# A change to a kernel

A Trainium2 kernel in raw Bass. Each change is traced through the code before it is run; then its result is given, and at the end why.

## The inputs

The reference program's inputs, by name, type and shape:

~~~text
x: float32 [1, 4096, 512]
ctx_1024: float32 [1, 3202, 512]
g_xattn: float32 [1]
g_ffn: float32 [1]
L0_xattn_w_sim: float32 [1536]
L0_xattn_b_sim: float32 [1]
L0_xattn_W_qv: float32 [2048, 512]
L0_xattn_b_qv: float32 [512]
L0_ffn_w_router: float32 [512, 8]
L0_ffn_b_router: float32 [8]
L0_ffn_w1: float32 [8, 512, 2048]
L0_ffn_b1: float32 [8, 2048]
L0_ffn_w2: float32 [8, 2048, 512]
L0_ffn_b2: float32 [8, 512]
~~~

## The kernel

This version passes the check below. Parts that the changes do not touch are left out, as marked.

~~~python
from contextlib import ExitStack
import concourse.bass as bass
from concourse import mybir
ALU = mybir.AluOpType
ACT = mybir.ActivationFunctionType
F32 = mybir.dt.float32
F16 = mybir.dt.float16
I32 = mybir.dt.int32
U32 = mybir.dt.uint32
AX = mybir.AxisListType
RMAX = bass.bass_isa.ReduceOp.max
P = 128
# ... lines 13 to 19 left out
class Steps:
    def __init__(self, eng, sem, call, per, start=0):
        self.eng, self.sem, self.per, self.n = eng, sem, per, 0
        self.base = call * per + start
    def step(self, instruction):
        instruction.then_inc(self.sem, 1)
        self.n += 1
        assert self.n <= self.per
    def wait(self):
        self.eng.wait_ge(self.sem, self.base + self.n)
    def link(self, instruction):
        self.step(instruction)
        self.wait()
# ... lines 33 to 38 left out
def cutter(arena):
    off = [0]
    def take(shape, dtype, at=None):
# ... lines 42 to 44 left out
        words = n * (2 if dtype == F16 else 4) // 4
# ... lines 46 to 58 left out
def attention(nc, ps, arena, cst, x, ctx, w_sim, b_sim, feats, rows, hc_out):
    D = x.shape[1]
    KD = D // P
    NI, J = x.shape[0], ctx.shape[0]
    IB = 256
    NB = NI // IB
    QT = IB // P
    JT = -(-J // P)
    NP = JT // 2
    JR = J - (JT - 1) * P
    AHEAD = 5
    SLOTS = NP + AHEAD
    assert JT == 2 * NP
    take, off = cutter(arena)
    ctxT = take([2, KD, JT * P], F16)
    S = take([SLOTS, 2, IB], F32)
    at = off[0]
    ctxN = take([JT, 2, D], F16)
    raw = take([JT, D], F32, at)
    eT = take([2, 2, KD, IB], F16)
    qT = take([2, KD, IB], F16)
    prob = take([3, 2, 2, IB], F16)
# ... lines 81 to 84 left out
    R = take([IB], F32)
    wrow = take([IB], F32)
    dg = take([2, QT, P], F32)
    xs = take([QT, D], F32)
    eh = take([QT, 2, D], F16)
# ... lines 90 to 93 left out
    ch = take([2, 2, D], F16, at)
    feat = take([2, 2, KD, IB], F16)
    e32 = take([KD, IB], F32)
    w1b = take([D], F32)
# ... lines 98 to 112 left out
    ident, identf, onesf = cst["ident"], cst["identf"], cst["onesf"]
    hc, wtot, cinv_g, cscale_g = hc_out["hc"], hc_out["wtot"], hc_out["ctx_inv"], hc_out["ctx_scale"]
    psS = ps[:, 0:2, :].rearrange("p s (h i) -> p s h i", h=2)
    psA = ps[:, 2:6, 0:IB]
    psT = [ps[:, 2 + h, :].bitcast(F16).rearrange("p (c i) -> p c i", i=P) for h in range(2)]
    psE = ps[:, 6, :].bitcast(F16).rearrange("p (c i) -> p c i", i=P)
    psL = ps[:, 6, 0:IB]
    psC = ps[:, 7, :]
    with ExitStack() as st:
        def sem(name):
            return st.enter_context(nc.semaphore(name))
# ... lines 124 to 132 left out
        x_loaded, ln_step, ln_sd, ln_hi, ln_t, et_ready, et_out, q_step, q_hi = (sem(s) for s in (
            "x_loaded", "ln_step", "ln_sd", "ln_hi", "ln_t", "et_ready", "et_out", "q_step", "q_hi"))
        qk_done, scores_ready, max_done, sub_done, exp_done, hi_done, p_ready, slot_free, av_done = (
            sem(s) for s in ("qk_done", "scores_ready", "max_done", "sub_done", "exp_done",
                             "hi_done", "p_ready", "slot_free", "av_done"))
        merge_done, mT_done, dg_step, mb_done, mb_ready, lsum_done, acc_step = (sem(s) for s in (
            "merge_done", "mT_done", "dg_step", "mb_done", "mb_ready", "lsum_done", "acc_step"))
# ... lines 140 to 144 left out
        LK = 5 * QT + 2
        QK = QT * (KD + 2)
        ACK, HK, EK, DK = KD + 1, 5, 2 * KD, 2 * QT + 2
        @block.sync
        def _(sp):
            def load_x(b):
                sp.dma_start(xs, x[bass.ds(b * IB, IB), :].rearrange("(q p) d -> p q d", p=P))\
                    .then_inc(x_loaded, 16)
            def store_e(b):
                sp.wait_ge(et_ready, QT * b + QT)
# ... lines 155 to 157 left out
                sp.wait_ge(et_out, 16 * b + 16)
            def store_f(c):
                sp.wait_ge(f_lo, KD * c + KD)
                sp.dma_start(feats[bass.ds(c, 1), :, 1:3, :].rearrange("o p f c -> (o p) (f c)"),
                             feat.rearrange("p f s k i -> p (f s k i)")).then_inc(f_out, 16)
# ... lines 163 to 174 stand in the diff
                                .then_inc(const_loaded, 16)
                    sp.dma_start(w1b, w_sim[0:D].partition_broadcast(P)).then_inc(const_loaded, 16)
                    sp.dma_start(bs, b_sim.partition_broadcast(P)).then_inc(const_loaded, 16)
            sp.wait_ge(tail_zero, 1)
            sp.dma_start(raw[0:JR, JT - 1, :], ctx[(JT - 1) * P:J, :]).then_inc(tail_loaded, 16)
# ... lines 180 to 182 left out
            for b in range(2):
                sp.wait_ge(ln_step, LK * (b + 1))
                load_x(b + 1)
                store_e(b)
            with sp.Fori(2, NB - 1) as b:
                sp.wait_ge(ln_step, LK * (b + 1))
                load_x(b + 1)
                store_e(b)
                store_f(b - 2)
            store_f(NB - 3)
            store_e(NB - 1)
            store_f(NB - 2)
            store_f(NB - 1)
            sp.wait_ge(rows_blank, 16)
        @block.gpsimd
        def _(pool):
            pool.memset(raw[:, JT - 1, :], 0.0).then_inc(tail_zero, 1)
            pool.memset(onesf, 1.0).then_inc(made, 1)
# ... lines 201 to 206 left out
            pool.iota(blank[:, D:D + 1].bitcast(U32), pattern=[[0, 1]], base=NI, channel_multiplier=0)\
# ... lines 208 to 216 left out
        def _(dve):
            def norm_stats(b):
                s = Steps(dve, ln_step, b, LK)
# ... lines 220 to 226 left out
            def norm(b):
                s = Steps(dve, ln_step, b, LK)
                s.n = 2 * QT
                dve.wait_ge(ln_sd, b + 1)
                s.link(dve.reciprocal(rs, sd))
                for q in range(QT):
                    s.step(dve.tensor_scalar(xs[:, q, :], xs[:, q, :], mv[:, q, 0:1], rs[:, q:q + 1],
                                             ALU.subtract, ALU.mult))
            def norm_lo(b):
                s = Steps(dve, ln_step, b, LK)
                s.n = 3 * QT + 1
                for q in range(QT):
                    dve.wait_ge(ln_hi, QT * b + q + 1)
                    s.step(dve.tensor_tensor(eh[:, q, 1, :], xs[:, q, :], eh[:, q, 0, :], ALU.subtract))
# ... lines 241 to 246 left out
            def query(b, q):
                s = Steps(dve, q_step, b, QK)
                s.n = q * (KD + 2)
                et = eT[:, bass.ds(b % 2, 1)].rearrange("p o s k i -> p (o s) k i")[:, :, :, q * P:(q + 1) * P]
                dve.wait_ge(et_ready, QT * b + q + 1)
                if q:
                    s.wait()
                s.link(dve.tensor_tensor(es, et[:, 0], et[:, 1], ALU.add))
# ... lines 255 to 260 stand in the diff
            def scale_of(s, sc, p2, m):
                s.link(dve.tensor_scalar(p2.bitcast(I32), m.bitcast(I32), EXPONENT, None, ALU.bitwise_and))
                s.link(dve.tensor_scalar(sc.bitcast(I32), p2.bitcast(I32), -1, float((254 + TOP) << 23),
                                         ALU.mult, ALU.add))
            def running_max(b, t):
                n = b * NP + t
                dve.wait_ge(scores_ready, n + 3)
                if t == 0:
                    dve.tensor_copy(M, slot_of(n)).then_inc(max_done, 1)
                else:
                    dve.wait_ge(max_done, n)
                    dve.tensor_tensor(M, M, slot_of(n), ALU.max).then_inc(max_done, 1)
# ... lines 273 to 291 left out
            def low_and_sum(a, first):
                dve.wait_ge(hi_done, a + 1)
                pr = prob[:, bass.ds(a % 3, 1)].rearrange("p o s h i -> p (o s) h i")
                dve.scalar_tensor_tensor(out=pr[:, 1], in0=slot_of(a), scalar=P_SCALE, in1=pr[:, 0],
                                         op0=ALU.mult, op1=ALU.subtract).then_inc(p_ready, 1)
                if first:
                    dve.tensor_copy(L, slot_of(a)).then_inc(slot_free, 1)
# ... lines 299 to 307 stand in the diff
                                         AX.X, ALU.max))
                s.link(dve.tensor_tensor(m2[:, 1, :], m2[:, 0, :], ew[:, bass.ds(c * QT, QT)], ALU.add))
                for n in range(2):
                    for q in range(QT):
                        s.step(dve.tensor_scalar(dg[:, n, q, :], identf, m2[:, n, q:q + 1], None, ALU.mult))
            def take_acc(c):
                s = Steps(dve, acc_step, c, ACK)
                dve.wait_ge(lsum_done, c + 1)
                s.link(dve.reciprocal(R, psL))
                dve.wait_ge(av_done, NP * (c + 1) + 3)
# ... lines 318 to 334 left out
            def pool_top(c):
                s = Steps(dve, hc_step, c, HK)
# ... lines 337 to 339 left out
            def pool_part(c, k):
                s = Steps(dve, e_step, c, EK)
                s.n = 2 * k
                et = eT[:, bass.ds(c % 2, 1)].rearrange("p o s k i -> p (o s) k i")
                if k:
                    s.wait()
                s.link(dve.tensor_tensor(e32[:, k, :], et[:, 0, k, :], et[:, 1, k, :], ALU.add))
                if k == 0:
                    dve.wait_ge(hc_w, 2 * c + 2)
                s.step(dve.tensor_tensor_reduce(out=Mc, in0=e32[:, k, :], in1=wrow, scale=1.0, scalar=0.0,
                                                op0=ALU.mult, op1=ALU.add, accum_out=hcp[:, k:k + 1]))
            def pool_update(c):
                s = Steps(dve, hc_step, c, HK)
                s.n = 3
                dve.wait_ge(e_step, EK * (c + 1))
                dve.tensor_copy(top, new)
                s.step(dve.scalar_tensor_tensor(out=hc, in0=hc, scalar=rr[:, 0:1], in1=hcp,
                                                op0=ALU.mult, op1=ALU.add))
# ... lines 358 to 371 stand in the diff
                    running_max(b, 1)
                low_and_sum(a0, True)
                pool_top(b - 1)
                if not last:
                    for t in range(2, AHEAD):
                        running_max(b, t)
                for t in range(NP):
                    if t + 1 < NP:
# ... lines 380 to 404 stand in the diff
            dve.memset(wtot, 0.0).then_inc(setup, 1)
            dve.wait_ge(made, 9)
            dve.tensor_copy(ident, identf).then_inc(setup, 1)
            dve.wait_ge(const_loaded, 64)
            dve.tensor_reduce(wmx, wcol, AX.X, ALU.max, apply_absolute_value=True).then_inc(setup, 1)
            norm_stats(0)
            s = Steps(dve, setup, 0, 11)
# ... lines 412 to 419 left out
            norm(0)
            norm_lo(0)
            for g in range(GROUPS):
                dve.wait_ge(ctx_loaded[g], 16)
                dve.tensor_reduce(cmax[:, g * GT:(g + 1) * GT], raw[:, g * GT:(g + 1) * GT, :], AX.X, ALU.max,
                                  apply_absolute_value=True)
# ... lines 426 to 431 stand in the diff
            dve.wait_ge(setup, 12)
            s = Steps(dve, g_step, 0, 7)
            s.step(dve.tensor_reduce(gmax, cmax, AX.X, ALU.max))
            dve.wait_ge(g_all, 1)
# ... lines 436 to 441 left out
            for t in range(NP):
                if t + 1 < NP:
                    split_pair(t + 1)
                if t >= 1:
                    running_max(0, t - 1)
                if t == 1:
                    norm_stats(1)
                if t == 3:
                    norm(1)
                if t == 4:
                    norm_lo(1)
# ... lines 453 to 458 stand in the diff
            iteration(NB - 1, norms=False)
            iteration(NB, last=True, norms=False)
            take_acc(NB - 1)
            for k in range(KD):
                products(NB - 1, k)
                lows(NB - 1, k)
        @block.scalar
        def _(act):
# ... lines 467 to 474 left out
            def turned(t):
                act.wait_ge(ct_done, 2 * t + 3)
                act.copy(ctxT[:, :, :, 2 * t * P:(2 * t + 1) * P],
                         psT[0].rearrange("p (s k) i -> p s k i", s=2)).then_inc(ct_act, 1)
            def norm_sd(b):
                act.wait_ge(ln_step, LK * b + 2 * QT)
                act.activation(sd, mv[:, :, 1], ACT.Sqrt, bias=lneps[:, 0:1], scale=1 / LN_SCALE ** 2)\
                   .then_inc(ln_sd, 1)
            def norm_hi(b):
# ... lines 484 to 497 stand in the diff
                act.wait_ge(q_step, QK * b + (KD + 2) * q + KD + 1)
                act.copy(qT[:, 0, :, q * P:(q + 1) * P], es).then_inc(q_hi, 1)
            def scores(b, t):
                n = b * NP + t
                act.wait_ge(qk_done, n + 1)
                act.wait_ge(slot_free, n + 1)
                slot = S[:, bass.ds(n % SLOTS, 1)].rearrange("p o h i -> p (o h) i")
                bank = psS[:, bass.ds(n % 2, 1)].rearrange("p o h i -> p (o h) i")
                if t < NP - 1:
                    act.activation(slot, bank, ACT.Identity, bias=zero[:, 0:1], scale=sinv[:, 0:1])\
                       .then_inc(scores_ready, 1)
                else:
                    act.activation(slot[:, 0, :], bank[:, 0, :], ACT.Identity, bias=zero[:, 0:1], scale=sinv[:, 0:1])
                    act.activation(slot[:, 1, :], bank[:, 1, :], ACT.Identity, bias=pad[:, 0:1], scale=sinv[:, 0:1])\
                       .then_inc(scores_ready, 1)
# ... lines 513 to 520 left out
            def high_hq(c, k):
                if k == 0:
                    act.wait_ge(acc_step, ACK * (c + 1))
                    act.wait_ge(f_out, 16 * (c + 1))
                act.copy(feat[:, 0, 0, k, :], hq[:, k, :]).then_inc(f_hi, 1)
            def high_eh(c, k):
                act.wait_ge(f_eh, KD * c + k + 1)
# ... lines 528 to 537 stand in the diff
                probabilities(a0 + 1)
                if not last:
                    for t in range(2, AHEAD):
                        scores(b, t)
                act.wait_ge(hc_step, HK * (b - 1) + 3)
                act.activation(rr, top, ACT.Exp, bias=neg[:, 0:1]).then_inc(hc_w, 1)
                act.activation(wrow, Mb[:, 1, :], ACT.Exp, bias=neg[:, 0:1], accum_out=ws).then_inc(hc_w, 1)
# ... lines 545 to 569 stand in the diff
            split_pair(0)
            for t in range(NP):
                if t + 1 < NP:
                    split_pair(t + 1)
                turned(t)
                if t >= 1:
                    scores(0, t - 1)
                if t == 2:
# ... lines 578 to 585 stand in the diff
            iteration(1, first=True)
            with act.Fori(2, NB - 1) as b:
                iteration(b)
            iteration(NB - 1, norms=False)
            iteration(NB, last=True, norms=False)
            for k in range(KD):
                high_hq(NB - 1, k)
# ... lines 593 to 607 stand in the diff
                    if t:
                        pe.wait_ge((ct_act, ct_dve)[h], t)
                    for s in range(2):
                        for k in range(KD):
                            mm = pe.transpose(psT[h][:, s * KD + k, :], ch[:, h, s, k * P:(k + 1) * P], ident)
                    mm.then_inc(ct_done, 1)
            def scores(b, t):
                n = b * NP + t
                pe.wait_ge(scores_ready, n + 1)
                for h in range(2):
                    out = psS[:, bass.ds(n % 2, 1), h, :].rearrange("p o i -> p (o i)")
                    for k in range(KD):
                        for s, r in ((0, 0), (0, 1), (1, 0)):
                            mm = pe.matmul(out, ctxT[:, s, k, (2 * t + h) * P:(2 * t + h + 1) * P], qT[:, r, k, :],
                                           start=(k == 0 and s + r == 0), stop=(k == KD - 1 and s == 1))
                mm.then_inc(qk_done, 1)
            def products(b, t):
                a = (b - 1) * NP + t
                pe.wait_ge(p_ready, a + 1)
                for h in range(2):
                    for k in range(KD):
                        for s, r in ((0, 0), (0, 1), (1, 0)):
                            mm = pe.matmul(
                                psA[:, k, :], ctxN[:, 2 * t + h, s, k * P:(k + 1) * P],
                                prob[:, bass.ds(a % 3, 1), r, h, :].rearrange("p o i -> p (o i)"),
                                start=(t + h + s + r == 0), stop=(t == NP - 1 and h == 1 and s == 1))
                mm.then_inc(av_done, 1)
            def sums(c):
                pe.wait_ge(slot_free, SLOTS + NP * (c + 1))
# ... lines 637 to 656 stand in the diff
                    pe.wait_ge(acc_step, ACK * (b - 1))
                if first:
                    pe.wait_ge(c_kept, JT)
                for t in range(NP):
# ... lines 661 to 672 stand in the diff
                    turn_ctx(t + 1)
                pe.wait_ge(ct_act, t + 1)
                pe.wait_ge(ct_dve, t + 1)
# ... lines 676 to 683 stand in the diff
            iteration(NB - 1, norms=False)
            iteration(NB, last=True, norms=False)
            sums(NB - 1)
def merge_and_route(nc, ps, arena, cst, x, w_qv, b_qv, g_x, g_f, w_r, b_r, feats, rows, x1_out, hc_in):
    D = x.shape[1]
    KD = D // P
    NI = x.shape[0]
    IB = 256
    NB, QT = NI // IB, IB // P
# ... lines 693 to 695 left out
    FT = 3 * KD
# ... lines 697 to 699 left out
    Wt = take([FT, 2, D], F16)
    ft = [take([3, 2, KD, IB], F16) for _ in range(2)]
    W = take([4 * KD, D], F32)
    x2 = [take([QT, D], F32) for _ in range(2)]
    xn = take([QT, D], F32)
    row = [take([QT, ROW], F32) for _ in range(2)]
    halves = [r.bitcast(F16) for r in row]
    xT = take([QT, 2, KD, P], F16)
    bqb, brb = take([D], F32), take([E], F32)
    wr, wrs = take([KD, E], F32), take([KD, 2, E], F16)
# ... lines 710 to 712 left out
    cY, cR, tx, tf, rw = (take([1], F32) for _ in range(5))
# ... lines 714 to 724 left out
    mask = take([QT, E], F16)
    count = take([E], F32)
    base, pos, ohp = take([QT, E], F32), take([QT, E], F32), take([2, QT, E], F32)
    pk, kp, dst, away = (take([2, QT], F32) for _ in range(4))
    dsti = [take([2, QT], U32) for _ in range(2)]
    wk, wsum, wi = take([2, QT], F32), take([QT], F32), take([QT], F32)
    tri, ones = take([P], F16), take([P], F16)
# ... lines 732 to 739 stand in the diff
        def sem(name):
            return st.enter_context(nc.semaphore(name))
        w_loaded, p_loaded, made, mx_done, mx_all, prep, w_hi, w_lo, t_done = (sem(s) for s in (
            "w_loaded", "p_loaded", "made2", "mx_done", "mx_all", "prep", "w_hi", "w_lo", "t_done"))
        f_loaded = [sem("f_loaded_0"), sem("f_loaded_1")]
        x_loaded = [sem("x2_loaded_0"), sem("x2_loaded_1")]
        x_stored = [sem("x1_stored_0"), sem("x1_stored_1")]
        y_done, y_step, sd_done, hi_done, turned, xt_ready, logits, e_done, r_step, counted = (sem(s) for s in (
            "y_done", "y_step", "sd_done", "row_hi", "turned", "xt_ready", "logits", "e_done", "r_step",
# ... lines 749 to 752 left out
        YK = 2 * QT + 2 * QT + 1 + 2 * QT
# ... lines 754 to 756 left out
        def _(sp):
# ... lines 758 to 763 left out
            def load(b, v):
                sp.dma_start(ft[v].rearrange("p f s k i -> p (f s k i)"),
                             feats[bass.ds(b, 1)].rearrange("o p f c -> (o p) (f c)")).then_inc(f_loaded[v], 16)
                sp.dma_start(x2[v], x[bass.ds(b * IB, IB), :].rearrange("(q p) d -> p q d", p=P))\
                    .then_inc(x_loaded[v], 16)
            def store(b, v, n):
                sp.wait_ge(y_step, YK * b + 2 * QT)
                apart(sp, sp_passed)
                sp.dma_start(x1_out[bass.ds(b * IB, IB), :].rearrange("(q p) d -> p q d", p=P), x2[v])\
# ... lines 773 to 777 left out
            with sp.Fori(0, NB // 2 - 1) as n:
                for v in range(2):
                    store(2 * n + v, v, n)
                    sp.wait_ge(y_step, YK * (2 * n + v + 1))
                    apart(sp, sp_passed)
                    sp.wait_ge(y_done, QT * (2 * n + v + 1))
                    load(2 * n + v + 2, v)
            for v in range(2):
                store(NB - 2 + v, v, NB // 2 - 1)
        @block.gpsimd
        def _(pool):
# ... lines 789 to 800 left out
            with pool.Fori(0, NB // 2) as n:
# ... lines 802 to 812 left out
        @block.vector
        def _(dve):
            def y_part(b, v, q):
                s = Steps(dve, y_step, b, YK)
# ... lines 817 to 823 stand in the diff
                s.n = 2 * QT
                s.wait()
                for q in range(QT):
                    s.step(dve.bn_stats(stats[:, q, :], x2[v][:, q, :]))
# ... lines 828 to 833 left out
                for q in range(QT):
                    s.step(dve.tensor_scalar(xn[:, q, :], x2[v][:, q, :], mv[:, q, 0:1], rs[:, q:q + 1],
                                             ALU.subtract, ALU.mult))
                for q in range(QT):
                    dve.wait_ge(hi_done, QT * b + q + 1)
                    s.step(dve.tensor_tensor(halves[v][:, q, D:2 * D], xn[:, q, :], halves[v][:, q, 0:D], ALU.subtract))
                assert s.n == YK
            def route_1(c):
                s = Steps(dve, r_step, c, RK)
# ... lines 843 to 864 left out
            def route_2(c, v, n):
                s = Steps(dve, r_step, c, RK)
# ... lines 867 to 888 left out
                info = row[v][:, :, D:D + 4]
# ... lines 890 to 902 left out
            s = Steps(dve, prep, 0, 40)
# ... lines 904 to 930 left out
            s.step(dve.tensor_scalar(cY, up2, tx[:, 0:1], 2.0 ** -TOP, ALU.mult, ALU.mult))
# ... lines 932 to 936 left out
            for v in range(2):
                s.step(dve.memset(row[v][:, :, D:D + 4], 0.0))
            ready = s.n
            s.wait()
            for k in range(FT):
                dve.wait_ge(w_hi, k + 1)
                dve.scalar_tensor_tensor(out=Wt[:, k, 1, :], in0=W[:, k, :], scalar=sc3[:, k // KD:k // KD + 1],
                                         in1=Wt[:, k, 0, :], op0=ALU.mult, op1=ALU.subtract).then_inc(w_lo, 1)
            def body(b, v, n, routed=True):
                dve.wait_ge(x_loaded[v], 16 * (n + 1))
                y_part(b, v, 0)
                if routed:
                    route_1(b - 1)
                y_part(b, v, 1)
                norm_part(b, v, n)
                if routed:
                    route_2(b - 1, 1 - v, n if v else n - 1)
            body(0, 0, 0, routed=False)
            body(1, 1, 0)
            with dve.Fori(1, NB // 2) as n:
                body(2 * n, 0, n)
                body(2 * n + 1, 1, n)
            route_1(NB - 1)
            route_2(NB - 1, 1, NB // 2 - 1)
        @block.scalar
        def _(act):
# ... lines 963 to 965 left out
            for k in range(FT):
                if k == 0:
                    act.wait_ge(prep, 17 + KD)
                act.mul(Wt[:, k, 0, :], W[:, k, :], sc3[:, k // KD:k // KD + 1]).then_inc(w_hi, 1)
            def body(b, v, n, routed=True):
                if routed:
# ... lines 972 to 978 stand in the diff
                act.activation(sd, mv[:, :, 1], ACT.Sqrt, bias=lneps[:, 0:1], scale=1 / LN_SCALE ** 2)\
                   .then_inc(sd_done, 1)
                act.wait_ge(row_free[v], n + 1)
                for q in range(QT):
                    act.wait_ge(y_step, YK * b + 4 * QT + 2 + q)
                    act.copy(halves[v][:, q, 0:D], xn[:, q, :]).then_inc(hi_done, 1)
# ... lines 985 to 991 stand in the diff
            body(0, 0, 0, routed=False)
            body(1, 1, 0)
            with act.Fori(1, NB // 2) as n:
                body(2 * n, 0, n)
                body(2 * n + 1, 1, n)
# ... lines 997 to 1024 stand in the diff
                                           start=(k + s + r == 0), stop=(k == KD - 1 and s == 1))
                mm.then_inc(logits, 1)
            def counts(c):
# ... lines 1028 to 1048 stand in the diff
    KD, KF = D // P, F // P
    CAP = rows.shape[0] // E
    ST = CAP // P
    HALF = CAP // 2
    ROW = rows.shape[1]
# ... lines 1054 to 1056 left out
    hT = take([KF, 2, CAP], F16)
    XT = take([2, KD, CAP], F16)
    Xr = take([ST, ROW], F32)
    Xh = Xr.bitcast(F16)
    h32 = [take([CAP], F32) for _ in range(2)]
    w1s = take([2, KD * F], F16)
    raw = take([KD * F], F32)
    w2s = take([2, KF * D], F16)
    b2b = take([D], F32)
    o32 = [take([D], F32) for _ in range(2)]
    oa = [take([D], F32) for _ in range(2)]
# ... lines 1068 to 1073 left out
    ident, identf = cst["ident"], cst["identf"]
    psH = ps[:, 0:4, 0:HALF].rearrange("p (v h) i -> p v h i", h=2)
    psO = ps[:, 4:6, :]
    psX = ps[:, 6, :].bitcast(F16).rearrange("p (c i) -> p c i", i=P)
    psB = ps[:, 7, 0:P]
    with ExitStack() as st:
        def sem(name):
            return st.enter_context(nc.semaphore(name))
# ... lines 1082 to 1084 left out
        x_loaded, x_turned, xt_ready, a_step = (sem(s) for s in ("rows_loaded", "x_turned", "xt3_ready", "a_step"))
# ... lines 1086 to 1092 left out
        def _(sp):
            def load_w(u, e, second):
                for c in range(4):
                    if second:
                        src = w2[bass.ds(e, 1), c * (F // 4):(c + 1) * (F // 4), :]\
                            .rearrange("o (j p) d -> p (o j) d", p=P)
                        dst = raw.rearrange("p (j d) -> p j d", d=D)[:, c * (KF // 4):(c + 1) * (KF // 4), :]
# ... lines 1100 to 1156 left out
        def _(dve):
            def max_part(u, c, second):
                dve.wait_ge(raw_loaded[c], 16 * (u + 1))
                n = KD * F // 4
                s = Steps(dve, mx_step, u, 5)
# ... lines 1162 to 1167 left out
            def scales(u, second):
                s = Steps(dve, s_step, u, SK)
# ... lines 1170 to 1178 left out
                else:
                    s.step(dve.tensor_scalar(s1.bitcast(I32), wp2.bitcast(I32), -1, float((254 + TOP) << 23),
                                             ALU.mult, ALU.add))
                    s.link(dve.scalar_tensor_tensor(out=hb, in0=mw, scalar=float(D), in1=mb, op0=ALU.mult,
# ... lines 1183 to 1194 left out
            def weights_of(e):
                s = Steps(dve, a_step, e, AK)
                info = Xr[:, :, D:D + 4]
# ... lines 1198 to 1203 left out
            def keep_weights(e):
                s = Steps(dve, a_step, e, AK)
# ... lines 1206 to 1260 left out
        def _(act):
# ... lines 1262 to 1267 left out
            def turned(e, t):
                act.wait_ge(x_turned, ST * e + t + 1)
                act.copy(XT[:, :, :, t * P:(t + 1) * P], psX.rearrange("p (s k) i -> p s k i", s=2))\
                   .then_inc(xt_ready, 1)
# ... lines 1272 to 1308 left out
        def _(pe):
            def turn(e, t):
                if t:
                    pe.wait_ge(xt_ready, ST * e + t)
                else:
                    pe.wait_ge(x_loaded, 16 * (e + 1))
                for s in range(2):
                    for k in range(KD):
                        mm = pe.transpose(psX[:, s * KD + k, :], Xh[:, t, s * D + k * P:s * D + (k + 1) * P], ident)
                mm.then_inc(x_turned, 1)
            def layer_1(e):
                pe.wait_ge(xt_ready, ST * (e + 1))
                pe.wait_ge(s_lo, CH * (2 * e + 1))
                for f in range(KF):
# ... lines 1323 to 1325 left out
                    for k in range(KD):
                        for s, r in ((0, 0), (0, 1), (1, 0)):
                            for h in range(2):
                                mm = pe.matmul(psH[:, f % 2, h, :], w1s[:, s, k * F + f * P:k * F + (f + 1) * P],
                                               XT[:, r, k, h * HALF:(h + 1) * HALF],
                                               start=(k + s + r == 0), stop=(k == KD - 1 and s == 1))
                    mm.then_inc(h_done, 1)
            def layer_2(e, more=True):
                pe.wait_ge(s_lo, CH * (2 * e + 2))
                for t in range(ST):
# ... lines 1336 to 1340 left out
                    for f in range(KF):
                        if t == 0:
                            pe.wait_ge(h_lo, e * KF + f + 1)
                        for s, r in ((0, 0), (0, 1), (1, 0)):
                            mm = pe.matmul(psO[:, t % 2, :], hT[:, f, s, t * P:(t + 1) * P],
                                           w2s[:, r, f * D:(f + 1) * D],
                                           start=(f + s + r == 0), stop=(f == KF - 1 and s == 1))
                    mm.then_inc(o_done, 1)
# ... lines 1349 to 1357 left out
def gated_layer(nc, x, ctx, g_x, g_f, w_sim, b_sim, w_qv, b_qv, w_r, b_r, w1, b1, w2, b2, out):
    x, ctx, out = (a.rearrange("o n d -> (o n) d") for a in (x, ctx, out))
    NI, D = x.shape
    E = w_r.shape[1]
    CAP = max(1, int(1.25 * NI / E))
    ROW = D + 4
    with ExitStack() as st:
        def sbuf(name, shape, dtype):
            return st.enter_context(nc.sbuf_tensor(name, shape, dtype))[:]
        arena = sbuf("arena", [P, 52400], F32)
        cst = {"ident": sbuf("ident", [P, P], F16), "identf": sbuf("identf", [P, P], F32),
               "onesf": sbuf("onesf", [P, P], F32)}
        pooled = sbuf("pooled", [P, 8], F32)
        hc = {"hc": pooled[:, 0:4], "wtot": pooled[:, 4:5], "ctx_inv": pooled[:, 5:6], "ctx_scale": pooled[:, 6:7]}
        ps = st.enter_context(nc.psum_tensor("ps", [P, 8, 512], F32))
        feats = nc.dram_tensor("feats", [NI // 256, P, 3, 2048], F16, kind="Internal").ap()
        rows = nc.dram_tensor("rows", [E * CAP, ROW], F32, kind="Internal").ap()
        attention(nc, ps, arena, cst, x, ctx, w_sim, b_sim, feats, rows, hc)
        merge_and_route(nc, ps, arena, cst, x, w_qv, b_qv, g_x, g_f, w_r, b_r, feats, rows, out, hc)
        experts(nc, ps, arena, cst, w1, b1, w2, b2, rows, out)
# ... lines 1378 to 1393 left out
~~~

## The check

Each version is built for the chip and then run in the instruction-level simulator with its race detector on. The run must end, and the outputs must be finite and agree with the reference within bounds. A version can fail by a data race, a semaphore race, a deadlock, NaN or inf, wrong values, a read of memory that it has not written, or a refusal by the build. The simulator fills memory that was never written with NaN and refuses most reads of bytes that still belong to an earlier tile. The race detector takes semaphore waits and drains, with what follows from them, as order. Queue order serves between TensorE's matmuls and transposes, except in the row-tile case below; on another engine it does not order a compute instruction's write after an earlier compute instruction's read, whatever the distance. It also counts as data races, when nothing orders them, two engines on one PSUM bank and 32-partition quadrant, reads included; two matmuls from different row tiles of one tiling mode into one bank and quadrant; and two Pool instructions in which different Q7 cores both read or both write the same 16 partitions, the cores being counted from each operand's start partition. A wait on an engine's compute instruction covers its earlier compute instructions. Most reads of SBUF or PSUM bytes last written under another tensor's name are refused, padding included.

## Change 1, to the kernel above

~~~diff
--- before.py
+++ after.py
@@ -163,12 +163,12 @@
                 sp.wait_ge(f_out, 16 * c + 32)
                 apart(sp, sp_passed)
             sp.sem_inc(f_out, 16)
+            load_x(0)
             for g in range(GROUPS):
                 sp.dma_start(raw[:, g * GT:(g + 1) * GT, :],
                              ctx[g * GT * P:(g + 1) * GT * P, :].rearrange("(j p) d -> p j d", p=P))\
                     .then_inc(ctx_loaded[g], 16)
                 if g == 0:
-                    load_x(0)
                     with nc.allow_non_contiguous_dma("two columns of w_sim, once"):
                         for n in (1, 2):
                             sp.dma_start(wcol[:, n - 1, :], w_sim[n * D:(n + 1) * D].rearrange("(k p) -> p k", p=P))\
@@ -255,6 +255,9 @@
                 for k in range(KD):
                     s.step(dve.tensor_scalar(es[:, k, :], es[:, k, :], wq[:, 1, k:k + 1], wq[:, 0, k:k + 1],
                                              ALU.mult, ALU.add))
+            def query_lo(b, q):
+                s = Steps(dve, q_step, b, QK)
+                s.n = q * (KD + 2) + KD + 1
                 dve.wait_ge(q_hi, QT * b + q + 1)
                 s.step(dve.tensor_tensor(qT[:, 1, :, q * P:(q + 1) * P], es, qT[:, 0, :, q * P:(q + 1) * P],
                                          ALU.subtract))
@@ -299,9 +302,10 @@
                 else:
                     dve.wait_ge(slot_free, SLOTS + a)
                     dve.tensor_tensor(L, L, slot_of(a), ALU.add).then_inc(slot_free, 1)
-            def maxima(c):
+            def merge_maxima(c):
                 dve.wait_ge(max_done, NP * (c + 1))
                 dve.tensor_tensor(Mc, M[:, 0, :], M[:, 1, :], ALU.max).then_inc(merge_done, 1)
+            def maxima(c):
                 dve.wait_ge(mT_done, c + 1)
                 s = Steps(dve, dg_step, c, DK)
                 s.link(dve.tensor_reduce(m2[:, 0, :], psC[:, 0:IB].rearrange("p (q i) -> p q i", q=QT),
@@ -358,14 +362,16 @@
                 s.link(dve.scalar_tensor_tensor(out=wtot, in0=wtot, scalar=rr[:, 0:1], in1=ws,
                                                 op0=ALU.mult, op1=ALU.add))
             def iteration(b, first=False, last=False, norms=True):
-                maxima(b - 1)
-                if not first:
+                if first:
+                    merge_maxima(0)
+                    maxima(0)
+                else:
                     take_acc(b - 2)
-                if not last:
-                    running_max(b, 0)
                 dve.wait_ge(mb_ready, b)
                 a0 = NP * (b - 1)
                 subtract(a0)
+                if not last:
+                    running_max(b, 0)
                 subtract(a0 + 1)
                 subtract(a0 + 2)
                 if not last:
@@ -380,25 +386,33 @@
                         low_and_sum(a0 + t + 1, False)
                     if t + 3 < NP:
                         subtract(a0 + t + 3)
-                    if not last and t + AHEAD < NP:
-                        running_max(b, t + AHEAD)
                     if not first and t < KD:
                         products(b - 2, t)
                     if not first and 1 <= t <= KD:
                         lows(b - 2, t - 1)
-                    if KD <= t < 2 * KD:
-                        pool_part(b - 1, t - KD)
-                    if t == 2 * KD:
+                    if 1 <= t <= KD:
+                        pool_part(b - 1, t - 1)
+                    if t == KD + 1:
                         pool_update(b - 1)
                     if norms:
-                        if t == 1:
+                        if t == 0:
                             norm_stats(b + 1)
+                        if t == 2:
+                            norm(b + 1)
                         if t == 4:
-                            norm(b + 1)
-                        if t == 5:
                             norm_lo(b + 1)
-                        if 11 <= t < 11 + QT:
-                            query(b + 1, t - 11)
+                    if not last:
+                        if t == 8:
+                            merge_maxima(b)
+                        if t == 10:
+                            maxima(b)
+                    if norms:
+                        if t in (8, 11):
+                            query(b + 1, (t - 8) // 3)
+                        if t in (10, 12):
+                            query_lo(b + 1, (t - 10) // 2)
+                    if not last and t + AHEAD < NP:
+                        running_max(b, t + AHEAD)
             dve.sem_inc(slot_free, SLOTS)
             dve.memset(top, NEVER).then_inc(setup, 1)
             dve.memset(hc, 0.0).then_inc(setup, 1)
@@ -426,6 +440,7 @@
                 if g == 0:
                     for q in range(QT):
                         query(0, q)
+                        query_lo(0, q)
             dve.wait_ge(tail_loaded, 16)
             dve.tensor_reduce(cmax[:, JT - 1:JT], raw[:, JT - 1, :], AX.X, ALU.max,
                               apply_absolute_value=True).then_inc(setup, 1)
@@ -453,6 +468,7 @@
             running_max(0, NP - 1)
             for q in range(QT):
                 query(1, q)
+                query_lo(1, q)
             iteration(1, first=True)
             with dve.Fori(2, NB - 1) as b:
                 iteration(b)
@@ -484,14 +500,13 @@
                 for q in range(QT):
                     act.wait_ge(ln_step, LK * b + 2 * QT + 2 + q)
                     act.copy(eh[:, q, 0, :], xs[:, q, :]).then_inc(ln_hi, 1)
-            def norm_turned(b, old):
-                if old:
+            def norm_turned(b, q, old):
+                if old and q == 0:
                     act.wait_ge(et_out, 16 * (b - 1))
                     act.wait_ge(e_step, EK * (b - 1))
                 et = eT[:, bass.ds(b % 2, 1)].rearrange("p o s k i -> p (o s k) i")
-                for q in range(QT):
-                    act.wait_ge(ln_t, QT * b + q + 1)
-                    act.copy(et[:, :, q * P:(q + 1) * P], psE).then_inc(et_ready, 1)
+                act.wait_ge(ln_t, QT * b + q + 1)
+                act.copy(et[:, :, q * P:(q + 1) * P], psE).then_inc(et_ready, 1)
             def query_hi(b, q, old):
                 if old and q == 0:
                     act.wait_ge(qk_done, NP * b)
@@ -528,10 +543,12 @@
                 act.copy(feat[:, 1, 0, k, :], ehs[:, k % 2, :]).then_inc(f_hi, 1)
             def iteration(b, first=False, last=False, norms=True):
                 a0 = NP * (b - 1)
-                if not last:
+                if first:
                     scores(b, 0)
                 act.wait_ge(mb_done, b)
                 act.copy(Mb, psC.rearrange("p (n i) -> p n i", n=2)).then_inc(mb_ready, 1)
+                if not first and not last:
+                    scores(b, 0)
                 probabilities(a0)
                 if not last:
                     scores(b, 1)
@@ -545,25 +562,26 @@
                 for t in range(NP):
                     if t + 2 < NP:
                         probabilities(a0 + t + 2)
-                    if not last and t + AHEAD < NP:
-                        scores(b, t + AHEAD)
                     if not first and t < KD:
                         high_hq(b - 2, t)
                         high_eh(b - 2, t)
                     if norms:
-                        if t == 2:
+                        if t == 1:
                             norm_sd(b + 1)
-                        if t == 4:
+                        if t == 3:
                             norm_hi(b + 1)
-                        if t == 9:
-                            norm_turned(b + 1, True)
-                        if 11 <= t < 11 + QT:
-                            query_hi(b + 1, t - 11, True)
+                        if t in (6, 10):
+                            norm_turned(b + 1, (t - 6) // 4, True)
+                        if t in (9, 12):
+                            query_hi(b + 1, (t - 9) // 3, True)
+                    if not last and t + AHEAD < NP:
+                        scores(b, t + AHEAD)
             act.sem_inc(scores_ready, 2)
             act.wait_ge(made, 9)
             norm_sd(0)
             norm_hi(0)
-            norm_turned(0, False)
+            for q in range(QT):
+                norm_turned(0, q, False)
             for q in range(QT):
                 query_hi(0, q, False)
             act.wait_ge(g_step, 7)
@@ -578,8 +596,8 @@
                     norm_sd(1)
                 if t == 4:
                     norm_hi(1)
-                if t == 6:
-                    norm_turned(1, False)
+                if t in (6, 7):
+                    norm_turned(1, t - 6, False)
             scores(0, NP - 1)
             for q in range(QT):
                 query_hi(1, q, True)
@@ -593,15 +611,14 @@
                 high_eh(NB - 1, k)
         @block.tensor
         def _(pe):
-            def turn_e(b):
-                for q in range(QT):
-                    pe.wait_ge(ln_step, LK * b + 3 * QT + 2 + q)
-                    if q:
-                        pe.wait_ge(et_ready, QT * b + q)
-                    for s in range(2):
-                        for k in range(KD):
-                            mm = pe.transpose(psE[:, s * KD + k, :], eh[:, q, s, k * P:(k + 1) * P], ident)
-                    mm.then_inc(ln_t, 1)
+            def turn_e(b, q):
+                pe.wait_ge(ln_step, LK * b + 3 * QT + 2 + q)
+                if q:
+                    pe.wait_ge(et_ready, QT * b + q)
+                for s in range(2):
+                    for k in range(KD):
+                        mm = pe.transpose(psE[:, s * KD + k, :], eh[:, q, s, k * P:(k + 1) * P], ident)
+                mm.then_inc(ln_t, 1)
             def turn_ctx(t):
                 for h in range(2):
                     pe.wait_ge(c_lo, 2 * t + h + 1)
@@ -637,20 +654,26 @@
                 for h in range(2):
                     mm = pe.matmul(psL, onesf, L[:, h, :], start=(h == 0), stop=(h == 1))
                 mm.then_inc(lsum_done, 1)
-            def iteration(b, first=False, last=False, norms=True):
-                pe.wait_ge(merge_done, b)
+            def turn_maxima(c):
+                pe.wait_ge(merge_done, c + 1)
                 for q in range(QT):
                     mm = pe.transpose(psC[:, q * P:(q + 1) * P], Mc[:, q * P:(q + 1) * P], identf)
                 mm.then_inc(mT_done, 1)
+            def spread_maxima(c):
+                pe.wait_ge(dg_step, DK * (c + 1))
+                pe.matmul(psC, onesf, dg.rearrange("p n q i -> p (n q i)"), start=True, stop=True)\
+                  .then_inc(mb_done, 1)
+            def iteration(b, first=False, last=False, norms=True):
                 if not last:
                     pe.wait_ge(q_step, QK * (b + 1))
-                    scores(b, 0)
-                pe.wait_ge(dg_step, DK * b)
-                pe.matmul(psC, onesf, dg.rearrange("p n q i -> p (n q i)"), start=True, stop=True)\
-                  .then_inc(mb_done, 1)
-                if not first:
+                if first:
+                    turn_maxima(0)
+                else:
                     sums(b - 2)
                 if not last:
+                    scores(b, 0)
+                    if first:
+                        spread_maxima(0)
                     for t in range(1, AHEAD):
                         scores(b, t)
                 if not first:
@@ -661,12 +684,18 @@
                     products(b, t)
                     if not last and t + AHEAD < NP:
                         scores(b, t + AHEAD)
-                    if norms and t == 8:
-                        turn_e(b + 1)
+                    if norms and t in (5, 7):
+                        turn_e(b + 1, (t - 5) // 2)
+                    if not last:
+                        if t == 9:
+                            turn_maxima(b)
+                        if t == 12:
+                            spread_maxima(b)
             pe.sem_inc(av_done, 3)
             pe.sem_inc(ct_done, 2)
             pe.wait_ge(setup, 4)
-            turn_e(0)
+            for q in range(QT):
+                turn_e(0, q)
             turn_ctx(0)
             for t in range(NP):
                 if t + 1 < NP:
@@ -676,8 +705,8 @@
                 if t == 0:
                     pe.wait_ge(q_step, QK)
                 scores(0, t)
-                if t == 5:
-                    turn_e(1)
+                if t in (5, 6):
+                    turn_e(1, t - 5)
             iteration(1, first=True)
             with pe.Fori(2, NB - 1) as b:
                 iteration(b)
@@ -732,8 +761,8 @@
     trif = take([P], F32)
     ident = cst["ident"]
     hc, wtot, cinv, cscale = hc_in["hc"], hc_in["wtot"], hc_in["ctx_inv"], hc_in["ctx_scale"]
-    psY = ps[:, 0:2, :]
-    psR = ps[:, 2, :].bitcast(F16).rearrange("p (c i) -> p c i", i=P)
+    psY = [ps[:, 0:2, :], ps[:, 6:8, :]]
+    psR = [ps[:, n, :].bitcast(F16).rearrange("p (c i) -> p c i", i=P) for n in (2, 5)]
     psG = ps[:, 3, 0:QT * E].rearrange("p (i e) -> p i e", e=E)
     psK = ps[:, 4, 0:2 * QT * E].rearrange("p (n e) -> p n e", e=E)
     with ExitStack() as st:
@@ -817,7 +846,7 @@
                 s.n = 2 * q
                 dve.wait_ge(y_done, QT * b + q + 1)
                 s.link(dve.tensor_tensor(x2[v][:, q, :], x2[v][:, q, :], bqb, ALU.add))
-                s.step(dve.scalar_tensor_tensor(out=x2[v][:, q, :], in0=psY[:, q, :], scalar=cY[:, 0:1],
+                s.step(dve.scalar_tensor_tensor(out=x2[v][:, q, :], in0=psY[v][:, q, :], scalar=cY[:, 0:1],
                                                 in1=x2[v][:, q, :], op0=ALU.mult, op1=ALU.add))
             def norm_part(b, v, n):
                 s = Steps(dve, y_step, b, YK)
@@ -972,7 +1001,7 @@
                     c = b - 1
                     for q in range(QT):
                         act.wait_ge(turned, QT * c + q + 1)
-                        act.copy(xT[:, q].rearrange("p s k i -> p (s k) i"), psR).then_inc(xt_ready, 1)
+                        act.copy(xT[:, q].rearrange("p s k i -> p (s k) i"), psR[q]).then_inc(xt_ready, 1)
                     act.wait_ge(r_step, RK * c + 3)
                     act.activation(ex, lg, ACT.Exp).then_inc(e_done, 1)
                 act.wait_ge(y_step, YK * b + 4 * QT)
@@ -985,7 +1014,7 @@
             def tail(c):
                 for q in range(QT):
                     act.wait_ge(turned, QT * c + q + 1)
-                    act.copy(xT[:, q].rearrange("p s k i -> p (s k) i"), psR).then_inc(xt_ready, 1)
+                    act.copy(xT[:, q].rearrange("p s k i -> p (s k) i"), psR[q]).then_inc(xt_ready, 1)
                 act.wait_ge(r_step, RK * c + 3)
                 act.activation(ex, lg, ACT.Exp).then_inc(e_done, 1)
             act.wait_ge(made, 5)
@@ -997,28 +1026,28 @@
             tail(NB - 1)
         @block.tensor
         def _(pe):
-            def merge(b, v, q, first=False):
-                if not first:
-                    pe.wait_ge(y_step, YK * (b - 1) + 2 * q + 2)
-                for k in range(FT):
+            def merge(b, v, q, part, first=False, old=True):
+                if old and part == 0:
+                    pe.wait_ge(y_step, YK * (b - 2) + 2 * q + 2)
+                for k in range(part * FT // 2, (part + 1) * FT // 2):
                     if first:
                         pe.wait_ge(w_lo, k + 1)
                     for s, r in ((0, 0), (0, 1), (1, 0)):
-                        mm = pe.matmul(psY[:, q, :], ft[v][:, k // KD, s, k % KD, q * P:(q + 1) * P], Wt[:, k, r, :],
+                        mm = pe.matmul(psY[v][:, q, :], ft[v][:, k // KD, s, k % KD, q * P:(q + 1) * P], Wt[:, k, r, :],
                                        start=(k + s + r == 0), stop=(k == FT - 1 and s == 1))
-                mm.then_inc(y_done, 1)
-            def router(c, v):
-                for q in range(QT):
-                    pe.wait_ge(y_step, YK * c + 4 * QT + 2 + QT + q + 1 - 1)
-                    if q:
-                        pe.wait_ge(xt_ready, QT * c + q)
+                if part == 1:
+                    mm.then_inc(y_done, 1)
+            def turn_rows(c, v):
+                for q in range(QT):
+                    pe.wait_ge(y_step, YK * c + 5 * QT + 2 + q)
                     for s in range(2):
                         for k in range(KD):
-                            mm = pe.transpose(psR[:, s * KD + k, :], halves[v][:, q, s * D + k * P:s * D + (k + 1) * P],
-                                              ident)
+                            mm = pe.transpose(psR[q][:, s * KD + k, :],
+                                              halves[v][:, q, s * D + k * P:s * D + (k + 1) * P], ident)
                     mm.then_inc(turned, 1)
-                for q in range(QT):
-                    pe.wait_ge(xt_ready, QT * c + q + 1)
+            def router(c):
+                pe.wait_ge(xt_ready, QT * (c + 1))
+                for q in range(QT):
                     for k in range(KD):
                         for s, r in ((0, 0), (0, 1), (1, 0)):
                             mm = pe.matmul(psG[:, q, :], xT[:, q, s, k, :], wrs[:, k, r, :],
@@ -1028,21 +1057,26 @@
                 pe.wait_ge(r_step, RK * c + R1)
                 pe.matmul(psK[:, 0:QT, :], tri, mask, start=True, stop=True)
                 pe.matmul(psK[:, QT:2 * QT, :], ones, mask, start=True, stop=True).then_inc(counted, 1)
-            def body(b, v, n, routed=True):
+            def body(b, v, n, routed=True, old=True):
                 pe.wait_ge(f_loaded[v], 16 * (n + 1))
-                merge(b, v, 0, first=not routed)
+                merge(b, v, 0, 0, not routed, old)
+                merge(b, v, 0, 1, not routed, old)
                 if routed:
-                    router(b - 1, 1 - v)
-                merge(b, v, 1, first=not routed)
+                    turn_rows(b - 1, 1 - v)
+                merge(b, v, 1, 0, not routed, old)
+                if routed:
+                    router(b - 1)
+                merge(b, v, 1, 1, not routed, old)
                 if routed:
                     counts(b - 1)
             pe.wait_ge(prep, 24 + KD)
-            body(0, 0, 0, routed=False)
-            body(1, 1, 0)
+            body(0, 0, 0, routed=False, old=False)
+            body(1, 1, 0, old=False)
             with pe.Fori(1, NB // 2) as n:
                 body(2 * n, 0, n)
                 body(2 * n + 1, 1, n)
-            router(NB - 1, 1)
+            turn_rows(NB - 1, 1)
+            router(NB - 1)
             counts(NB - 1)
 def experts(nc, ps, arena, cst, w1, b1, w2, b2, rows, out):
     E, D, F = w1.shape
~~~

### Trace

1. Hunks in order.
 - SP: `load_x(0)` moves ahead of the context loads (xs, `x_loaded`).
 - DVE: `query` is split into `query` and `query_lo` (es, qT, `q_step`, `q_hi`). `maxima` is split into `merge_maxima` (M to Mc, `merge_done`) and `maxima` (psC bank 7, m2, dg, `dg_step`).
 - DVE `iteration`: block b's maxima move into iteration b at t=8 and t=10. `running_max(b, 0)` follows `subtract(a0)`. `pool_part` moves to t=1..KD, `pool_update` to KD+1, norms to 0/2/4, queries to 8/11 and lows to 10/12.
 - ACT: `norm_turned` goes per q (psE bank 6, eT, `et_ready`). Scores follow the other work.
 - PE: `turn_e` goes per q; `turn_maxima` at t=9, `spread_maxima` at t=12; `sums` moves earlier. The setup loops are adapted.
 - Merge phase: psY becomes banks 0-1 and 6-7, psR banks 2 and 5. `merge` has two parts, and `router` is split into `turn_rows` and `router`.

2. Sizes. `feats` has 2048 = 2·KD·IB columns, so KD=4 and D=512; QT=2. The old `11 <= t < 11 + QT` needs trips 11 and 12, so NP≥13. For NP=14 the long buffers take 14336 + 9728 + 14336 = 38400 words. The other printed takes add 11264, giving 49664. M, L, Mb (512 each), Mc (256), es (512), hq (1024) and ehs (512) bring 53504, against 52400, unless some unseen take overlays another. NP=13 is therefore the likely value.

3. Does `merge_maxima(b)` at t=8 wait for its own future? It waits `max_done` at NP*(b+1). `running_max(b, t+5)` ends trip t: trips 0..7 give 5..12, and 0..4 run before the loop. With NP=13 all 13 are issued before trip 8. With a larger NP this would hang; the size count speaks against that.

4. Slots, SLOTS=18. ACT `scores(b, t+5)` needs `slot_free` at 13b+t+6, that is 18 plus low_and_sum through a0+t. DVE issues `low_and_sum(a0+t+1)` in trip t, so a0+t came a trip earlier. At t=7 (scores 12), a0+7 came in trip 6. The PE side waits for the score two before, which ACT handled two trips earlier. No cycle.

5. Norm chain by trips: DVE stats 0, ACT sd 1, DVE norm 2, ACT hi 3, DVE lo 4, PE turn q0 5, ACT copy q0 6, PE turn q1 7 (waits `et_ready` QT*(b+1)+1, from ACT trip 6), ACT copy q1 10. Query: DVE 8, ACT hi 9, DVE lo 10, DVE query q1 11, ACT hi 12, DVE lo 12. `(t - 8) // 3`, `(t - 10) // 2`, `(t - 9) // 3`, `(t - 6) // 4` and `(t - 5) // 2` all give 0 and 1. Only the last edge lies in one trip, and ACT needs nothing from DVE trip 12 there. No cycle.

6. Is es overwritten early by `query(b+1, 1)`? It starts with `s.wait()` at KD+2 = 6, the step of `query_lo(.,0)`, which itself waited `q_hi`. Both readers are complete. qT: `query_hi` q=0 waits `qk_done` NP*(b+1), so every score matmul of block b has read qT.

7. Bank 6, shared by psE and psL. `sums(b-2)` comes after `pe.wait_ge(q_step, QK * (b + 1))`, which implies the queries of block b and hence both ACT psE copies. The last iteration skips the wait, but its block's copies were covered one iteration earlier. `turn_e(b+1, 0)` at t=5 follows `acc_step` ACK*(b-1), so DVE has read psL. Setup's `turn_e(1, 0)` follows `q_step` QK, so block 0's psE copies are done. Setup q=1 at PE t=6 waits for the ACT copy at t=6, which needs PE t=5. Closed.

8. Bank 7 and Mc. `turn_maxima(b)` waits `merge_done` b+1; DVE signals that after `mb_ready` b, so ACT has read the old spread. `maxima` waits `mT_done`; `spread_maxima` waits all of `dg_step`, so DVE's psC reads precede the matmul. dg is rewritten only after `mb_ready`, which follows the earlier spread. Iteration 1 makes spreads 0 and 1, so ACT's `mb_done` b is right afterwards.

9. `pool_part` has `out=Mc`. Could it clobber the maxima? Its writes are at trips 1..4, `pool_update` waits `e_step` EK*(c+1) at trip 5, and the merge writes Mc at trip 8. The earlier transpose read was covered by `mT_done`. Closed by those waits.

10. Mb: can ACT's next copy overtake a subtract now that the spread is early? The last subtract, a0+12, is at DVE trip 9, and `maxima(b)` at trip 10. ACT's `mb_done` b+1 follows `dg_step`, which covers the earlier DVE work. ACT's own wrow read is covered because DVE waited `hc_w` in `pool_part`. M: `running_max(b+1, 0)` rewrites it after `mT_done`, hence after the merge read it.

11. e32 is the riskiest overlay in time. eT has two buffers, so block b-2 is already replaced when `products(b-2, k)` runs; products must take e from e32 or another retained copy. `pool_part(b-1, k)` writes e32[k] at trip k+1, after products(k) at trip k and after `lows(b-2, k)`. The body of `lows` is left out. ACT `high_eh(c, k)` waits `f_eh` and raises `f_hi`; the low part needs the high part ACT writes. If `lows` waits that `f_hi`, the read is closed. The order, pool one trip late and after lows, fits that. Its text cannot be confirmed.

12. eT rewrite: `norm_turned(b+1, 0)` waits `et_out` 16b, the store of block b-1, and `e_step` EK*b, reached at DVE trip 4. ACT is at trip 6. q=1 inherits both waits.

13. ew: `maxima(b)` reads ew columns of block b. Its writer is left out; whether computed once or with the norms of block b (iteration b-1, t=4), the later `q_hi` waits cover earlier DVE instructions.

14. L, R: `sums(b-2)` reads L before `low_and_sum(a0, True)`, since `take_acc` waits `lsum_done`. `slot_free` 18+13(b-1) was met in the previous iteration. xs(0) is a separate take with its own semaphore, and raw spans exactly ctxN's bytes, so the earlier load disturbs nothing.

15. Merge phase, psY. `merge(b, v, q, 0)` waits `YK * (b - 2) + 2 * q + 2`, the second step of `y_part(b-2, q)`, which read that same bank. Blocks 0 and 1 use unread pairs with `old=False`. FT=12 splits 0..5 and 6..11; `start` is only at k=0 and `y_done` only in part 1. The q=1 group stays open across router (bank 3). The Trainium skill's PSUM page confines a first_mm clear to its own 2 KiB bank, so nothing is lost.

16. psR[q]: rewritten by `turn_rows(c)` after `router(c-1)` waited `xt_ready` QT*c, so ACT has read both. 5QT+2+q equals the old expression. Each bank holds 1024 fp16 = 8·128. xT is rewritten after `turned`, which follows the earlier PE matmuls, and the Trainium skill says matmuls complete in program order. psG: norm_part(c) follows route_1(c-1) on DVE, so the y_step wait covers the old read.

17. Merge deadlock check at body b: turn_rows(b-1) needs DVE body b-1, which needs PE body b-1's merge and router(b-2), both issued. counts(b-1) needs route_1(b-1), fed by merge q=0 and router(b-1), already issued. Block 1 and the tail follow the same order.

18. Weighing: no failing place found. What remains is the inferred NP (a hang if it exceeds 13) and the unseen `lows` wait guarding e32 (a race if missing). The riskiest new access is the e32 write in `pool_part`, expected to close through `f_hi` in `lows`. The forecast is a pass.

Verdict before the run: it passes the check (chance of passing: 83 in 100).

### Result

The version passed the check.

## Why change 1 passed

A near version failed with a data race:

~~~text
PsumBankConflict: PSUM bank conflict (core 0): PE WRITE(ps) and the earlier Activation READ(ps) both use PSUM bank 6, partitions 0-31, and nothing orders them: the earlier instruction is Activation instruction #116 and engine PE is only synchronized with Activation instructions through #115.
Prior Instruction I-2279 : ACT TensorCopy wait:S[ln_t]>=6 out=[dt.float16@arena_set+71808:[[104800, 128], [256, 8], [1, 128]]] in=[dt.float16@ps_set+6144:[[8192, 128], [1, 1024]]]  update:S[et_ready]++1
[cut]
~~~

From that version to this one (the hunks that bear on the fault; 5 others are left out):

~~~diff
--- before.py
+++ after.py
@@ -665,4 +665,6 @@
                   .then_inc(mb_done, 1)
             def iteration(b, first=False, last=False, norms=True):
+                if not last:
+                    pe.wait_ge(q_step, QK * (b + 1))
                 if first:
                     turn_maxima(0)
~~~

The easiest place to break is PSUM bank 6, where `psE` and `psL` both live. The change moves ACT's second `psE` copy of block b+1 to trip 10 and moves `sums` ahead of the scores. In this version PE first executes `pe.wait_ge(q_step, QK * (b + 1))`. The queries behind that count each waited `et_ready`, QT*b+q+1, so both copies of block b are finished before `sums(b-2)` writes `psL`.

The near version does not have that wait at the head of `iteration`, ahead of `sums`; whether it stands later there is not printed. Its message names an ACT read with `ln_t` >= 6, which is QT*b+q+1 for b=2, q=1, and a PE write to bank 6 ordered only through ACT #115 while the read is #116. The write is likely `sums(0)` in iteration 2. `sums` itself waits `slot_free`, which reaches back to the last `probabilities`; with NP=13 that is issued in ACT trip 10, just before the copy, so it falls short of it.

The deciding rule comes from the task's checker and the message: two engines on one bank and quadrant need an order, reads included. The Trainium skill's PSUM page agrees that such a pair collides. In the last iteration, which skips the wait, block NB-1's copies were already covered by the wait of iteration NB-1.

On a chip. No chip run of this version is shown, and a pass in the simulator leaves that open.

The trace in hindsight. The forecast was right; step 7 decides it, with the `q_step` wait and the last iteration both covered. Step 18 ranked e32 as riskiest, whereas the near run broke at bank 6.

The message settles the NP that step 2 inferred. With NP=13, `ctxT` 13312, `S` 9216 and `ctxN` 13312 words make 35840, or 71680 fp16 elements; adding 128 for q=1 gives the printed 71808. So step 3's hang does not arise.

Step 11 rested on the left-out `lows` and on a guess about `products`; step 13 on the left-out writer of `ew`. The pass settles both for the checker, though not by which line.

To carry over. When a write to a PSUM bank shared by two views moves earlier on one engine, check that a wait covering the other engine's last read of that bank comes before the write, and not merely before the work that follows it.
